# Sharing the second-level weight combinations between GpSimd and VectorE, with the expert mixing moved to other steps

A Trainium2 kernel in Tile, reviewed for correctness before it was run.

## The reference

~~~python
import numpy as np
import jax
import jax.numpy as jnp
def _softmax(x, axis=-1):
    return jax.nn.softmax(x, axis=axis)
def _gelu(x):
    return jax.nn.gelu(x, approximate=True)
def _silu(x):
    return jax.nn.silu(x)
def _sigmoid(x):
    return jax.nn.sigmoid(x)
def _layernorm(x, axis=-1, eps=1e-05):
    m = jnp.mean(x, axis=axis, keepdims=True)
    v = jnp.var(x, axis=axis, keepdims=True)
    return (x - m) / jnp.sqrt(v + eps)
def _scatter_add(tgt, idx, src, axis=0):
    return tgt.at[idx].add(src)
def _segment_sum(src, seg, n):
    return jax.ops.segment_sum(src, seg, n)
kernel_name = 'mk_adaln_ffn_d2_seqx_r2_715063'
def setup_inputs(seed: int=0):
    np.random.seed(seed)
    _w = jnp.asarray
    def _rec_inputs():
        import jax
        import jax.numpy as jnp
        _rk = jax.random.key(seed)
        x = -0.000125 + 0.9999 * jax.random.normal(jax.random.fold_in(_rk, 1), (32, 128, 2048), jnp.float32)
        _lenS = 128 - jax.random.randint(jax.random.fold_in(_rk, 7), (32,), 0, max(1, 128 // 4) + 1, jnp.int32)
        _lenS2 = 128 - jax.random.randint(jax.random.fold_in(_rk, 8), (32,), 0, max(1, 128 // 4) + 1, jnp.int32)
        cond_128 = 0.0061147 + 1.02565 * jax.random.normal(jax.random.fold_in(_rk, 11), (32, 128), jnp.float32)
        fside_S_0 = -0.022604 + 0.987366 * jax.random.normal(jax.random.fold_in(_rk, 12), (128,), jnp.float32)
        return (x, cond_128, fside_S_0)
    x, cond_128, fside_S_0 = _rec_inputs()
    def _L0_cond_setup():
        import jax, jax.numpy as jnp
        import numpy as np
        K = 8
        T = 1.0
        D_EMBD = 128
        IN_C = 128
        OUT_C = 128
        BS = 32
        H = 2048
        HID = 128
        key = jax.random.key(seed)
        ks = jax.random.split(key, 10)
        s = lambda fan_in: 1.0 / np.sqrt(fan_in)
        return {'x': jax.random.normal(ks[0], (BS, IN_C, H), dtype=jnp.float32), 'embedding': jax.random.normal(ks[1], (BS, D_EMBD), dtype=jnp.float32), 'W0': jax.random.normal(ks[2], (D_EMBD, HID), dtype=jnp.float32) * s(D_EMBD), 'b0': jnp.zeros((HID,), dtype=jnp.float32), 'W1': jax.random.normal(ks[3], (HID, HID), dtype=jnp.float32) * s(HID), 'b1': jnp.zeros((HID,), dtype=jnp.float32), 'W2': jax.random.normal(ks[4], (HID, K), dtype=jnp.float32) * s(HID), 'b2': jnp.zeros((K,), dtype=jnp.float32), 'weight': jax.random.normal(ks[5], (K, OUT_C, IN_C, 1), dtype=jnp.float32) * s(IN_C), 'bias_k': jax.random.normal(ks[6], (K, OUT_C), dtype=jnp.float32) * 0.1}
    _L0_cond_all = _L0_cond_setup()
    _L0_cond_in = {k: v for k, v in _L0_cond_all.items() if k in ('W0', 'b0', 'W1', 'b1', 'W2', 'b2', 'weight', 'bias_k')}
    del _L0_cond_all
    def _L0_ffn_setup():
        import jax, jax.numpy as jnp
        import numpy as np
        key = jax.random.key(seed)
        k = jax.random.split(key, 6)
        x = jax.random.normal(k[0], (4, 1024, 2048), jnp.float32)
        W = jax.random.normal(k[1], (2048, 2048), jnp.float32) * 0.02
        bias = jax.random.normal(k[2], (2048,), jnp.float32) * 0.02
        A = jax.random.normal(k[3], (16, 16, 2048), jnp.float32) * 0.02
        Bf = jax.random.normal(k[4], (16, 2048, 16), jnp.float32) * 0.02
        coeffs = jax.random.uniform(k[5], (16,), jnp.float32)
        scales = jnp.full((16,), 0.5, jnp.float32)
        return {'x': x, 'W': W, 'bias': bias, 'A': A, 'Bf': Bf, 'coeffs': coeffs, 'scales': scales}
    _L0_ffn_all = _L0_ffn_setup()
    _L0_ffn_in = {k: v for k, v in _L0_ffn_all.items() if k in ('W', 'bias', 'A', 'Bf', 'coeffs', 'scales')}
    del _L0_ffn_all
    def _L1_cond_setup():
        import jax, jax.numpy as jnp
        import numpy as np
        from jax import lax
        N, C_IN, L = (32, 128, 2048)
        C_OUT, K, GROUPS = (128, 9, 4)
        C_DIM, PAD, STRIDE = (128, 4, 1)
        key = jax.random.key(seed)
        k1, k2, k3, k4, k5 = jax.random.split(key, 5)
        x = jax.random.normal(k1, (N, C_IN, L), dtype=jnp.float32)
        c = jax.random.normal(k2, (N, C_DIM), dtype=jnp.float32)
        weight = jax.random.normal(k3, (C_OUT, C_IN // GROUPS, K), dtype=jnp.float32)
        c_weight = jax.random.normal(k4, (C_OUT, C_DIM), dtype=jnp.float32)
        bias = jax.random.normal(k5, (C_OUT,), dtype=jnp.float32)
        return {'x': x, 'c': c, 'weight': weight, 'c_weight': c_weight, 'bias': bias}
    _L1_cond_all = _L1_cond_setup()
    _L1_cond_in = {k: v for k, v in _L1_cond_all.items() if k in ('weight', 'c_weight')}
    del _L1_cond_all
    def _L1_ffn_setup():
        import jax, jax.numpy as jnp
        import numpy as np
        B, L, H, Dh, M = (4, 1024, 16, 128, 512)
        D = H * Dh
        key = jax.random.key(seed)
        kx, ku, kd, kp = jax.random.split(key, 4)
        x = jax.random.normal(kx, (B, L, D), dtype=jnp.float32)
        up = jax.random.normal(ku, (H, Dh, M), dtype=jnp.float32)
        down = jax.random.normal(kd, (H, M, Dh), dtype=jnp.float32)
        perm = jax.random.permutation(kp, D)
        return {'x': x, 'up': up, 'down': down, 'perm': perm}
    _L1_ffn_all = _L1_ffn_setup()
    _L1_ffn_in = {k: v for k, v in _L1_ffn_all.items() if k in ('up', 'down', 'perm')}
    del _L1_ffn_all
    return {'x': x, 'cond_128': cond_128, 'fside_S_0': fside_S_0, 'L0_cond_W0': _L0_cond_in['W0'], 'L0_cond_b0': _L0_cond_in['b0'], 'L0_cond_W1': _L0_cond_in['W1'], 'L0_cond_b1': _L0_cond_in['b1'], 'L0_cond_W2': _L0_cond_in['W2'], 'L0_cond_b2': _L0_cond_in['b2'], 'L0_cond_weight': _L0_cond_in['weight'], 'L0_cond_bias_k': _L0_cond_in['bias_k'], 'L0_ffn_W': _L0_ffn_in['W'], 'L0_ffn_bias': _L0_ffn_in['bias'], 'L0_ffn_A': _L0_ffn_in['A'], 'L0_ffn_Bf': _L0_ffn_in['Bf'], 'L0_ffn_coeffs': _L0_ffn_in['coeffs'], 'L0_ffn_scales': _L0_ffn_in['scales'], 'L1_cond_weight': _L1_cond_in['weight'], 'L1_cond_c_weight': _L1_cond_in['c_weight'], 'L1_ffn_up': _L1_ffn_in['up'], 'L1_ffn_down': _L1_ffn_in['down'], 'L1_ffn_perm': _L1_ffn_in['perm']}
def reference(x, cond_128, fside_S_0, L0_cond_W0, L0_cond_b0, L0_cond_W1, L0_cond_b1, L0_cond_W2, L0_cond_b2, L0_cond_weight, L0_cond_bias_k, L0_ffn_W, L0_ffn_bias, L0_ffn_A, L0_ffn_Bf, L0_ffn_coeffs, L0_ffn_scales, L1_cond_weight, L1_cond_c_weight, L1_ffn_up, L1_ffn_down, L1_ffn_perm):
    import jax
    import jax.numpy as jnp
    def _L0_cond_ref(x, embedding, W0, b0, W1, b1, W2, b2, weight, bias_k):
        import jax, jax.numpy as jnp
        import numpy as np
        K = 8
        T = 1.0
        D_EMBD = 128
        IN_C = 128
        OUT_C = 128
        BS = 32
        H = 2048
        HID = 128
        h = jax.nn.gelu(embedding @ W0 + b0, approximate=False)
        h = jax.nn.gelu(h @ W1 + b1, approximate=False)
        att = jax.nn.softmax((h @ W2 + b2) / T, axis=-1)
        agg_w = jnp.einsum('bk,koi->boi', att, weight[..., 0])
        agg_b = att @ bias_k
        out = jnp.einsum('boi,bih->boh', agg_w, x) + agg_b[:, :, None]
        return out
    def _L0_ffn_ref(x, W, bias, A, Bf, coeffs, scales):
        import jax, jax.numpy as jnp
        import numpy as np
        out = jnp.einsum('bsd,od->bso', x, W) + bias
        xa = jnp.einsum('bsd,erd->ebsr', x, A)
        w = coeffs * scales
        upd = jnp.einsum('ebsr,eor,e->bso', xa, Bf, w)
        return out + upd
    def _L1_cond_ref(x, c, weight, c_weight, bias):
        import jax, jax.numpy as jnp
        import numpy as np
        from jax import lax
        N, C_IN, L = (32, 128, 2048)
        C_OUT, K, GROUPS = (128, 9, 4)
        C_DIM, PAD, STRIDE = (128, 4, 1)
        out = lax.conv_general_dilated(x, weight, window_strides=(STRIDE,), padding=[(PAD, PAD)], dimension_numbers=('NCH', 'OIH', 'NCH'), feature_group_count=GROUPS)
        ctx = jnp.einsum('nd,od->no', c, c_weight)
        out = out + ctx[:, :, None] + bias[None, :, None]
        return out
    def _L1_ffn_ref(x, up, down, perm):
        import jax, jax.numpy as jnp
        import numpy as np
        B, L, H, Dh, M = (4, 1024, 16, 128, 512)
        D = H * Dh
        b, l, Dm = x.shape
        h, d = (up.shape[0], up.shape[1])
        unperm = jnp.argsort(perm)
        t = x.reshape(b * l, Dm)
        t = t[:, perm]
        t = t.reshape(b * l, h, d)
        t = jnp.einsum('bhd,hdm->bhm', t, up)
        t = jax.nn.gelu(t, approximate=False)
        t = jnp.einsum('bhm,hmd->bhd', t, down)
        t = t.reshape(b * l, h * d)
        t = t[:, unperm]
        out = t.reshape(b, l, Dm)
        return out
    x = x + _L0_ffn_ref(_L0_cond_ref(x, cond_128, L0_cond_W0, L0_cond_b0, L0_cond_W1, L0_cond_b1, L0_cond_W2, L0_cond_b2, L0_cond_weight, L0_cond_bias_k), L0_ffn_W, L0_ffn_bias, L0_ffn_A, L0_ffn_Bf, L0_ffn_coeffs, L0_ffn_scales)
    x = x + _L1_ffn_ref(_L1_cond_ref(x, cond_128, L1_cond_weight, L1_cond_c_weight, fside_S_0), L1_ffn_up, L1_ffn_down, L1_ffn_perm)
    return x
_drawn_inputs = setup_inputs
def setup_inputs(seed=0):
    import zlib
    import numpy as np
    out = dict(_drawn_inputs(seed))
    spreads = {'L0_cond_b0': (0.0, 0.657),
     'L0_cond_b1': (0.0, 0.412),
     'L0_cond_b2': (0.0, 0.372),
     'L0_ffn_scales': (0.5, 0.6)}
    factors = {'L0_ffn_bias': 3.416, 'L0_ffn_coeffs': 5.354}
    for name, (base, spread) in spreads.items():
        noise = np.random.default_rng([zlib.crc32(name.encode()), seed]).standard_normal(out[name].shape)
        drawn = base * np.exp(spread * noise) if base else spread * noise
        out[name] = jnp.asarray(drawn.astype(out[name].dtype))
    for name, factor in factors.items():
        out[name] = (out[name] * factor).astype(out[name].dtype)
    return out
~~~

## The kernel before

This version passed the check below.

Parts that the change does not touch are left out, as marked.

~~~python
from contextlib import ExitStack
import concourse.bass as bass
import concourse.tile as tile
from concourse import mybir
from concourse.masks import make_identity
from concourse._compat import with_exitstack
FP = mybir.dt.float32
I32 = mybir.dt.int32
AF = mybir.ActivationFunctionType
ALU = mybir.AluOpType
AX = mybir.AxisListType
PSUM = bass.MemoryType.PSUM
DRAM = bass.MemoryType.DRAM
P = 128
B = 32
L = 2048
QW = 512
KEXP = 8
GR = 4
GC = 32
TAPS = 9
NPH = 4
NK = 4
NM = QW // NK
NQ = QW // 2
NCH = L // P
NH = 16
MC = 4
GB = 4
NG = B // GB
GT = GB * P
SLOTS = 24
SMALLS = (
    ("cond", B), ("W0", P), ("b0", 1), ("W1", P), ("b1", 1), ("W2", KEXP), ("b2", KEXP),
    ("bias_k", KEXP), ("cw", GR * P), ("fside", GR),
)
ROUNDS = ("P1", "P2", "P6", "P7", "P5", "P3", "P4")
THIRD = ("P2", "P6", "P7", "P5", "P3")
SKIP = (("P2", 3), ("P6", 3), ("P5", 3))
# ... lines 40 to 56 left out
):
    nc = tc.nc
    dram = ctx.enter_context(tc.tile_pool(name="dram", bufs=1, space=DRAM))
    const = ctx.enter_context(tc.tile_pool(name="const", bufs=1))
    agp = ctx.enter_context(tc.tile_pool(name="agp", bufs=2))
    big = ctx.enter_context(tc.tile_pool(name="big", bufs=SLOTS))
    psum = ctx.enter_context(tc.tile_pool(name="psum", bufs=1, space=PSUM))
    banks = [psum.tile([P, QW], FP, name=f"bank{i}", tag=f"bank{i}") for i in range(8)]
    def slot(name, shape=(P, L)):
        return big.tile(list(shape), FP, name=name, tag="s")
    def bank():
        return banks.pop(0)
    def done(*ps):
        banks.extend(ps)
    def halves(t):
        return [t[:, r * NQ : (r + 1) * NQ] for r in range(2)]
    def scratch(name, shape=(P, L)):
        return dram.tile(list(shape), FP, name=name, tag=name)
    hx_d = [scratch(f"hx_d{g}", (L, 2, GT)) for g in range(NG)]
    wb_d = {
        (kh, oh, kc): scratch(f"wb_d{kh}{oh}{kc}")
# ... lines 78 to 82 left out
    tw_d = scratch("tw_d")
    te_d = scratch("te_d", (P, KEXP * P))
    ag_d = [scratch(f"ag_d{i}") for i in range(B // NCH)]
    part_d = {
        (n, g): scratch(f"{n}_d{g}")
        for n in ("s2", "p1", "u1", "u2", "u3", "c00", "c01", "c10", "c11")
        for g in range(NG)
    }
    ident = const.tile([B, B], FP, name="ident", tag="ident")
    make_identity(nc, ident)
    mix = const.tile([P, KEXP, P], FP, name="mix", tag="mix")
    att_bc = const.tile([P, B * KEXP], FP, name="att_bc", tag="att_bc")
    aggb = const.tile([P, B], FP, name="aggb", tag="aggb")
    ctxb = const.tile([P, GR, B], FP, name="ctxb", tag="ctxb")
    ctx34 = const.tile([P, GR, B], FP, name="ctx34", tag="ctx34")
    pos = const.tile([P, NH], I32, name="pos", tag="pos")
    row = const.tile([P, NH], I32, name="row", tag="row")
    orow = const.tile([P, NG, NH], I32, name="orow", tag="orow")
    wsc = const.tile([P, 2], FP, name="wsc", tag="wsc")
    cs = const.tile([P, 4], FP, name="cs", tag="cs")
# ... lines 103 to 111 left out
    def a_scale(h, k0, k1):
        for c in range(2):
            cols = a_sb[h][:, c, :, k0:k1]
            nc.vector.tensor_scalar(cols, cols, wsc[:, c : c + 1], None, ALU.mult)
    def b_load(h, q, o0=0, n=QW):
        i0 = (2 * h + q) * QW + o0
# ... lines 118 to 126 left out
    def w_load(kh, oh, kc):
        t = slot(f"w_{kh}{oh}{kc}", (P, 2, 2, QW))
        nc.sync.dma_start(t.rearrange("p k o c -> p (k o c)"), WT[kh, oh, kc])
        return t
    def w_store(k, t):
        nc.gpsimd.dma_start(wb_d[k], t.rearrange("p k o c -> p (k o c)"))
    def w_make(k, t, between=lambda: None):
        kh, oh, kc = k
        for oi in range(2):
            for ki in range(2):
                pw = bank()
                n = QW // 2 if k == (0, 0, 0) and oi == 0 else QW
                for o0 in range(0, QW, n):
                    for c in range(2):
# ... lines 141 to 145 left out
                done(pw)
                between()
        w_store(k, t)
    def a_combine(kh, tt):
        s = slot(f"sa_{kh}", (P, 4, 4, P))
        x11, x12, x21, x22 = (a_sb[kh][:, c, ki] for ki in range(2) for c in range(2))
        tt(s[:, 0], x21, x22, ALU.add)
        tt(s[:, 1], s[:, 0], x11, ALU.subtract)
        tt(s[:, 2], x11, x21, ALU.subtract)
        tt(s[:, 3], x12, s[:, 1], ALU.subtract)
        return {
            "P1": x11, "P2": x12, "P3": s[:, 3], "P4": x22,
            "P5": s[:, 0], "P6": s[:, 1], "P7": s[:, 2],
        }
    def b_combine(oh, tt):
        t = slot(f"tb_{oh}", (P, 4, QW))
        b11, b12, b21, b22 = (bf_sb[oh][:, c, oi] for c in range(2) for oi in range(2))
        parts = [
            (t[:, 0], b12, b11), (t[:, 1], b22, t[:, 0]), (t[:, 2], b22, b12), (t[:, 3], b21, t[:, 1])
        ]
        def part():
            if parts:
                tt(*parts.pop(0), ALU.subtract)
        return part, {
            "P1": b11, "P2": b21, "P3": b22, "P4": t[:, 3],
            "P5": t[:, 0], "P6": t[:, 1], "P7": t[:, 2],
        }
    def w_make_two(ks, ts, sa, tb):
        pxs, pys, pzs = ([bank() for _ in ks] for _ in range(3))
        def product(n, ps, first, last, ki, oi):
            for (_, _, kc), p, t in zip(ks, ps, ts):
                nc.tensor.matmul(
                    p, lhsT=sa[n][:, kc], rhs=tb[n], start=first, stop=last, skip_group_check=True
                )
                nc.vector.tensor_tensor(t[:, ki, oi], p, t[:, ki, oi], ALU.add)
        product("P1", pxs, True, False, 0, 0)
        product("P2", pzs, True, True, 0, 0)
        done(*pzs)
        product("P6", pxs, False, False, 0, 1)
        product("P5", pys, True, False, 1, 1)
        product("P7", pxs, False, False, 1, 1)
        product("P3", pys, False, True, 0, 1)
        done(*pys)
        product("P4", pxs, False, True, 1, 0)
        done(*pxs)
        for k, t in zip(ks, ts):
            w_store(k, t)
    def row_sums(oh, t):
        for ki in range(2):
            nc.vector.tensor_tensor(wsum[:, oh], wsum[:, oh], t[:, ki], ALU.add)
    def inner_weights(name, ts, between=lambda kc: None):
        t1, t2, t4 = (slot(f"{name}_t{k}", (P, 4, QW)) for k in (1, 2, 4))
        tt = nc.gpsimd.tensor_tensor
        for kc, t in enumerate(ts):
            between(kc)
            b11, b12, b21, b22 = (t[:, ki, oi] for ki in range(2) for oi in range(2))
            tt(t1[:, kc], b12, b11, ALU.subtract)
            tt(t2[:, kc], b22, t1[:, kc], ALU.subtract)
            tt(t4[:, kc], b21, t2[:, kc], ALU.subtract)
        for t in ts:
            tt(t[:, 0, 1], t[:, 1, 1], t[:, 0, 1], ALU.subtract)
        return {
            "t4": t4,
            "P1": [t[:, 0, 0] for t in ts], "P2": [t[:, 1, 0] for t in ts],
            "P3": [t[:, 1, 1] for t in ts], "P7": [t[:, 0, 1] for t in ts],
            "P4": [t4[:, kc] for kc in range(4)], "P5": [t1[:, kc] for kc in range(4)],
            "P6": [t2[:, kc] for kc in range(4)],
        }
    def x_load(g, tp, kh):
        t = slot(f"xt_{g}{tp}{kh}", (P, 2, 2, QW))
        nc.sync.dma_start(t.rearrange("p k s c -> p (k s c)"), xT[g, tp, kh])
        return t
    def part_load(n, g, shape=(P, 2, 2, QW)):
        t = slot(f"{n}_{g}", shape)
        nc.sync.dma_start(t.rearrange("p k s c -> p (k s c)"), part_d[n, g])
        return t
    def part_store(n, g, t, eng=nc.gpsimd):
        eng.dma_start(part_d[n, g], t.rearrange("p k s c -> p (k s c)"))
    def pieces(out, a, b, op):
        for i in range(2):
            for j in range(2):
                nc.gpsimd.tensor_tensor(out[:, i, j], a[:, i, j], b[:, i, j], op)
    def x_loads(r, g):
        return {
            "P1": lambda: [x_load(g, 0, 0)],
            "P2": lambda: [x_load(g, 0, 1)],
            "P6": lambda: [x_load(g, 1, 0), x_load(g, 1, 1), x_load(g, 0, 0)],
            "P7": lambda: [x_load(g, 0, 0), x_load(g, 1, 0)],
            "P5": lambda: [x_load(g, 1, 0), x_load(g, 1, 1)],
            "P4": lambda: [x_load(g, 1, 1)],
            "P3": lambda: [x_load(g, 0, 1), part_load("s2", g)],
        }[r]()
    def x_combine(r, g, ts):
        a = ts[0]
        tt = nc.gpsimd.tensor_tensor
        if r == "P6":
            b, a, c = ts
            pieces(b, b, a, ALU.add)
            pieces(a, b, c, ALU.subtract)
            part_store("s2", g, a)
        if r in ("P7", "P5", "P3"):
            pieces(a, a, ts[1], ALU.add if r == "P5" else ALU.subtract)
        xa[steps.index((r, g))] = a
        s = slot(f"s_{r}{g}", (P, 4, QW))
        a11, a12, a21, a22 = a[:, 0, 0], a[:, 1, 0], a[:, 0, 1], a[:, 1, 1]
        tt(s[:, 0], a21, a22, ALU.add)
        tt(s[:, 1], s[:, 0], a11, ALU.subtract)
        tt(s[:, 2], a11, a21, ALU.subtract)
        tt(s[:, 3], a12, s[:, 1], ALU.subtract)
        return {
            "P1": a11, "P2": a12, "P3": s[:, 3], "P4": a22,
            "P5": s[:, 0], "P6": s[:, 1], "P7": s[:, 2],
        }
    xa = {}
    ADDED = {
        "P1": [(None, "p1")],
        "P2": [("p1", "c00")],
        "P6": [("p1", "u1")],
# ... lines 264 to 267 left out
    }
    def multiply(r, g, lhs, rhs, olds, between):
        px, py, pz = bank(), bank(), bank()
        accs = olds if olds[0] is not None else [slot(f"m_{r}{g}", (P, 2, 2, QW))]
        fresh = set()
        def add(si, oi, ps):
            for acc in accs:
                to = acc[:, si, oi]
                if olds[0] is not None or (si, oi) in fresh:
                    nc.vector.tensor_tensor(to, ps, to, ALU.add)
                else:
                    nc.scalar.copy(to, ps)
            fresh.add((si, oi))
        def product(k, ps, first, last):
            for kc in range(4):
                nc.tensor.matmul(
                    ps, lhsT=lhs[k][:, bass.ts(kc, P)], rhs=rhs[k][kc],
                    start=first and kc == 0, stop=last and kc == 3, skip_group_check=True,
                )
        product("P1", px, True, False)
        add(0, 0, px)
        between(0)
        product("P2", pz, True, True)
        add(0, 0, pz)
        done(pz)
        between(1)
        product("P6", px, False, False)
        add(0, 1, px)
        between(2)
        product("P5", py, True, False)
        add(1, 1, py)
        between(3)
        product("P7", px, False, False)
        add(1, 1, px)
        between(4)
        product("P3", py, False, True)
        add(0, 1, py)
        done(py)
        between(5)
        product("P4", px, False, True)
        add(1, 0, px)
        done(px)
        for (_, new), acc in zip(ADDED[r], accs):
            part_store(new, g, acc, nc.sync)
    def third_weights(name, rhs):
        ops, quarters = [], []
        for i, k in enumerate(("P2", "P4")):
            t = slot(f"{name}_q{i}", (P, 4, 2, NQ))
            q = {"P1": [], "P2": [], "P3": [], "P4": [], "P5": [], "P6": [], "P7": []}
            for kc in range(2):
                (r11, r12), (r21, r22) = (halves(rhs[k][2 * h + kc]) for h in range(2))
                for n, r in zip(q, (r11, r21, r22, t[:, 3, kc], t[:, 0, kc], t[:, 1, kc], t[:, 2, kc])):
                    q[n].append(r)
                if i == 0:
                    tt = nc.gpsimd.tensor_tensor
                    tt(t[:, 0, kc], r12, r11, ALU.subtract)
                    tt(t[:, 1, kc], r22, t[:, 0, kc], ALU.subtract)
                    tt(t[:, 2, kc], r22, r12, ALU.subtract)
                    tt(t[:, 3, kc], r21, t[:, 1, kc], ALU.subtract)
            quarters.append(q)
        (r11, r12), (r21, r22) = (
            [rhs["t4"][:, 2 * h : 2 * h + 2, n * NQ : (n + 1) * NQ] for n in range(2)]
            for h in range(2)
        )
        ops = [
            (t[:, 0], r12, r11), (t[:, 1], r22, t[:, 0]), (t[:, 2], r22, r12), (t[:, 3], r21, t[:, 1])
        ]
        return quarters, ops
    def in_pair(r, g):
        return r in THIRD and (r, g // 2) not in SKIP
    def third_inputs(i, eng):
        (x11, x12), (x21, x22) = (
# ... lines 340 to 343 left out
        tt(t[:, 0], x21, x22, ALU.add)
        tt(t[:, 1], t[:, 0], x11, ALU.subtract)
        tt(t[:, 2], x11, x21, ALU.subtract)
        tt(t[:, 3], x12, t[:, 1], ALU.subtract)
        return {
            "P1": x11, "P2": x12, "P3": t[:, 3], "P4": x22,
            "P5": t[:, 0], "P6": t[:, 1], "P7": t[:, 2],
        }
    def multiply_third(r, g, lhs, rhs, olds, between, quarters, sq):
        px, py = bank(), bank()
        if sq:
            qx, qy, qz = bank(), bank(), bank()
            both = [held.pop(), olds]
        def add(si, oi, ps):
            for acc in olds:
                nc.vector.tensor_tensor(acc[:, si, oi], ps, acc[:, si, oi], ALU.add)
        def product(k, ps, first, last):
            for kc in range(4):
                nc.tensor.matmul(
                    ps, lhsT=lhs[k][:, bass.ts(kc, P)], rhs=rhs[k][kc],
                    start=first and kc == 0, stop=last and kc == 3, skip_group_check=True,
                )
        def quarter(k, ps, first, last, *to):
            if not sq:
                return
            for i, out in enumerate(halves(ps)):
                for kc in range(2):
                    nc.tensor.matmul(
                        out, lhsT=sq[k][:, i, bass.ts(kc, P)], rhs=quarters[i][k][kc],
                        start=first and i == 0 and kc == 0, stop=last and i == 1 and kc == 1,
                        skip_group_check=True,
                    )
            for b, h in to:
                for acc in both[b]:
# ... lines 378 to 380 left out
                    )
        product("P1", px, True, False)
        add(0, 0, px)
        between(0)
        quarter("P1", qx if sq else None, True, False, (0, 0))
        quarter("P2", qz if sq else None, True, True, (0, 0))
        if sq:
            done(qz)
        product("P5", py, True, False)
        add(1, 1, py)
        between(1)
        quarter("P6", qx if sq else None, False, False, (0, 1))
        quarter("P5", qy if sq else None, True, False, (1, 1))
        product("P6", px, False, False)
        add(0, 1, px)
        between(2)
        quarter("P7", qx if sq else None, False, False, (1, 1))
        quarter("P3", qy if sq else None, False, True, (0, 1))
        if sq:
            done(qy)
        product("P3", py, False, True)
        add(0, 1, py)
        done(py)
        between(3)
        quarter("P4", qx if sq else None, False, True, (1, 0))
        if sq:
            done(qx)
        product("P7", px, False, True)
        add(1, 1, px)
        add(1, 0, px)
        done(px)
        between(4)
        between(5)
        if not sq:
            held.append(olds)
            return
        for b, accs in enumerate(both):
            for (_, new), acc in zip(ADDED[r], accs):
                part_store(new, g - 1 + b, acc, nc.sync)
    held = []
    def outer_weights(r, kc):
        def get(d):
            t = slot(f"wo_{r}{kc}", (P, 2, 2, QW))
            nc.sync.dma_start(t.rearrange("p k o c -> p (k o c)"), d)
            return t
        def w(kh, oh):
            return wb_d[kh, oh, kc]
        srcs = {
            "P6": [w(1, 1), w(0, 1), w(0, 0)],
# ... lines 430 to 433 left out
        }[r]
        ts = [get(d) for d in srcs]
        def combine():
            if len(ts) > 1:
                pieces(ts[0], ts[0], ts[1], ALU.subtract)
            if len(ts) > 2:
                pieces(ts[0], ts[0], ts[2], ALU.add)
                nc.gpsimd.dma_start(t2_d[kc], ts[0].rearrange("p k o c -> p (k o c)"))
            return ts[0]
        return combine
    ags = {}
    late, ins, pms, xgs, x1ts, va, vb, hts, open_ = {}, {}, {}, {}, {}, {}, {}, {}, {}
    def mixed_kernel(b, ks):
# ... lines 447 to 449 left out
        for k in ks:
            att = att_bc[:, b * KEXP + k : b * KEXP + k + 1]
            if k == 0:
                nc.vector.tensor_scalar(ag, mix[:, 0], att, None, ALU.mult)
            else:
                nc.vector.scalar_tensor_tensor(ag, mix[:, k], att, ag, ALU.mult, ALU.add)
        if b % NCH == NCH - 1 and ks[-1] == KEXP - 1:
            nc.gpsimd.dma_start(ag_d[b // NCH], ags.pop(b // NCH).rearrange("p b c -> p (b c)"))
    def mix_loads(b):
        g, tp, s = b // GB, b % GB // 2, b % 2
        ag = agp.tile([P, P], FP, name=f"agl_{b}", tag="ag")
        nc.sync.dma_start(ag, ag_d[b // NCH][:, bass.ts(b % NCH, P)])
        u = slot(f"u_{b}", (P, NPH, QW))
        for oh in range(2):
# ... lines 464 to 470 left out
    def mix_bias(b):
        xt = ins[b][1]
        for f in range(NPH):
            nc.gpsimd.tensor_tensor(xt[:, f], xt[:, f], late["fb"][:, f], ALU.add)
    def mix_begin(b):
        pms[b] = [bank() for f in range(NPH)]
        for f, pm in enumerate(pms[b]):
            nc.scalar.mul(pm, late["w1"][:, f], aggb[:, b : b + 1])
    def mix_work(b):
        u, xt, ag = ins.pop(b)
        c, j = divmod(b, 2)
        if j == 0:
            xgs[c] = [slot(f"xg_{c}_{i}", (P, 2, 2, QW)) for i in range(2)]
        for f, pm in enumerate(pms.pop(b)):
            nc.tensor.matmul(
                pm, lhsT=ag, rhs=u[:, f], start=False, stop=True, skip_group_check=True
# ... lines 487 to 522 left out
    def conv_inputs(c, i, part):
# ... lines 524 to 548 left out
        else:
# ... lines 550 to 554 left out
            stt(w5, d[0][:, :, 1:NM], 0.25, w5, ALU.mult, ALU.add)
    def conv_product(ps, k, i, v, first, last):
        for r, (out, rhs) in enumerate(zip(halves(ps), halves(v))):
            w = late["tw"][:, k - 1] if 1 <= k <= 4 else late["te"][:, k // 5]
# ... lines 559 to 571 left out
    def conv_tile(c, i, name):
        return agp.tile([P, QW], FP, name=f"{name}_{c}{i}", tag=name, bufs=1)
# ... lines 574 to 594 left out
    def conv_end(c, i):
        px, q, s, r = open_.pop((c, i))
        y = va[c, i]
        pd = bank()
        conv_product(pd, 5, i, vb[c][:, i, 1], True, True)
        conv_product(px, 0, i, vb[c][:, i, 0], False, True)
        stt = nc.vector.scalar_tensor_tensor
        nc.vector.tensor_tensor(y[:, 1], q, s, ALU.add)
# ... lines 603 to 607 left out
    def conv_rows(c, i):
        if i == 0:
            hts[c] = [rows_tile(f"ht_{c}{h}") for h in range(2)]
        y = va.pop((c, i))
        for k in (1, 2, 3, 0):
            rows(hts[c][k // 2], k % 2, i, y[:, k].rearrange("p (r j m) -> p r j m", r=2, j=2))
        if i == 1:
            for h, t in enumerate(hts.pop(c)):
                store(c, 0, h, t)
    def stage(k, f):
# ... lines 618 to 643 left out
    def third_rest(c, n):
# ... lines 645 to 653 left out
        if n == 8:
            xgs.pop(c)
    ws = []
    t_ring, gl_ring = [], []
# ... lines 658 to 664 left out
    def gather(g, h, t):
        nc.gpsimd.indirect_dma_start(
            out=t.rearrange("p k t -> p (k t)"), out_offset=None,
            in_=hx_d[g].rearrange("l k t -> l (k t)"),
            in_offset=bass.IndirectOffsetOnAxis(ap=row[:, h : h + 1], axis=0),
        )
    def gather_two(k):
        for i in range(2):
            ts[k + i] = t_ring.pop(0)
            gather(*heads[k + i], ts[k + i])
    def ffn_up(g, h, t):
        gl = [gl_ring.pop(0) for m in range(MC)]
        w = ws[h // 2][:, h % 2]
        for m in range(MC):
# ... lines 679 to 683 left out
            done(pu)
        return gl
    def ffn_down(g, h, gl, t):
        pd = bank()
# ... lines 688 to 695 left out
        done(pd)
        nc.gpsimd.indirect_dma_start(
            out=out, out_offset=bass.IndirectOffsetOnAxis(ap=orow[:, g, h : h + 1], axis=0),
            in_=t[:, 1], in_offset=None,
        )
        t_ring.append(t)
    def pair(k):
        t = slot(f"ws{k}", (P, 2, 8 * P))
        nc.sync.dma_start(t.rearrange("p h w -> p (h w)"), ffw[k])
        ws.append(t)
    def late_loads():
        late["tw"] = slot("tw_l", (P, 4, GR, P))
# ... lines 708 to 714 left out
    def small():
        sm = slot("small")
        used = [0]
        def take(rows, cols):
            used[0] += cols
            return sm[0:rows, used[0] - cols : used[0]]
        cond_s, w0, b0s, w1, b1s, w2, b2s, bk, cw, fb = (take(P, n) for _, n in SMALLS)
        nc.scalar.dma_start(sm[:, 0 : used[0]], smalls)
        nc.scalar.dma_start(pos, perm)
        nc.scalar.dma_start(mix, mixT)
        h0, h1 = take(P, B), take(P, B)
        lg, ex, att = (take(B, KEXP) for _ in range(3))
        mx, su, rs = (take(B, 1) for _ in range(3))
        adiag = take(B, B * KEXP)
        ones = take(P, P)
        nc.gpsimd.memset(ones, 1.0)
        yield
        p0 = bank()
# ... lines 733 to 741 left out
        p2 = bank()
        nc.tensor.matmul(p2[:B, :KEXP], lhsT=h1, rhs=w2, start=True, stop=True)
        nc.vector.tensor_tensor(lg, p2[:B, :KEXP], b2s[0:B], ALU.add)
        done(p2)
        nc.vector.tensor_reduce(mx, lg, AX.X, ALU.max)
        nc.vector.tensor_scalar(lg, lg, mx, None, ALU.subtract)
        nc.scalar.activation(ex, lg, AF.Exp)
        nc.vector.tensor_reduce(su, ex, AX.X, ALU.add)
        nc.vector.reciprocal(rs, su)
        nc.vector.tensor_scalar(att, ex, rs, None, ALU.mult)
        nc.vector.tensor_tensor(
            adiag.rearrange("b (c k) -> b c k", k=KEXP),
            ident.unsqueeze(2).to_broadcast([B, B, KEXP]),
            att.unsqueeze(1).to_broadcast([B, B, KEXP]),
            ALU.mult,
        )
        yield
        p3 = bank()
        nc.tensor.matmul(p3[:, : B * KEXP], lhsT=ones[0:B], rhs=adiag, start=True, stop=True)
        nc.vector.tensor_copy(att_bc, p3[:, : B * KEXP])
        done(p3)
        ab = att_bc.rearrange("p (b k) -> p b k", k=KEXP)
        nc.vector.tensor_scalar(aggb, ab[:, :, 0], bk[:, 0:1], None, ALU.mult)
        for k in range(1, KEXP):
            nc.vector.scalar_tensor_tensor(
                aggb, ab[:, :, k], bk[:, k : k + 1], aggb, ALU.mult, ALU.add
            )
        for r in range(GR):
# ... lines 770 to 772 left out
            )
            nc.vector.tensor_scalar(ctxb[:, r], p4[:, :B], fb[:, r : r + 1], None, ALU.add)
            done(p4)
        nc.vector.tensor_scalar(ctx34, ctxb, 0.75, None, ALU.mult)
        nc.vector.tensor_scalar(row, pos, 3, 9, ALU.bitwise_and, ALU.logical_shift_left)
        nc.vector.tensor_scalar(
            orow[:, 0], pos, 0x1FC, None, ALU.bitwise_and
        )
        nc.vector.tensor_scalar(orow[:, 1], pos, 9, None, ALU.logical_shift_right)
        nc.vector.tensor_tensor(row, row, orow[:, 0], ALU.add)
        nc.vector.tensor_tensor(row, row, orow[:, 1], ALU.add)
        for g in range(NG):
            nc.vector.tensor_scalar(orow[:, g], pos, g * L, None, ALU.add)
        yield
        while len(made) < 16:
            yield
        wsq = slot("wsq", (P, NPH, 16, GC))
# ... lines 790 to 808 left out
        yield
        tw, t1 = slot("tw", (P, 4, GR, P)), slot("t1", (P, 4, GR, P))
        nc.sync.dma_start(t1[:, 0:3], toep)
        yield
        yield
        T0, T1, T2 = (t1[:, i] for i in range(3))
        stt = nc.vector.scalar_tensor_tensor
        nc.vector.tensor_tensor(tw[:, 1], T0, T2, ALU.add)
# ... lines 817 to 826 left out
        nc.sync.dma_start(tw_d, tw.rearrange("p k r c -> p (k r c)"))
        yield
        nc.scalar.mul(T0, T0, 0.25)
        nc.scalar.mul(T1, T2, 4.0)
        nc.sync.dma_start(te_d, t1[:, 0:2].rearrange("p k r c -> p (k r c)"))
        yield
    ctx.enter_context(tc.manual_schedule())
    made = []
    blocks = [
        (kh, oh, kc) for kh, oh in ((0, 0), (0, 1), (1, 1), (1, 0)) for kc in range(4)
    ]
    steps = [(r, g) for r in ROUNDS for g in range(NG)]
    warm_up()
    nc.sync.dma_start(cs, coeffs)
    nc.vector.tensor_tensor(wsc, cs[:, 0:2], cs[:, 2:4], ALU.mult)
    a_load(0, 0, 1)
    a_scale(0, 0, 1)
    b_load(0, 0, 0, QW // 2)
    b_load(0, 0, QW // 2, QW // 2)
    b_load(0, 1)
    a_load(0, 1, 4)
    a_scale(0, 1, 4)
    wt = {k: w_load(*k) for k in blocks[0:2]}
    xs = {0: [x_load(0, 0, 0)]}
    for k in blocks[2:4]:
        wt[k] = w_load(*k)
    for q in range(2):
        b_load(1, q)
    for k in blocks[4:6]:
        wt[k] = w_load(*k)
    nc.gpsimd.memset(wsum, 0.0)
    lhs, sa, tb = {}, {}, {}
    sa[0] = a_combine(0, nc.gpsimd.tensor_tensor)
    first = [wt.pop(k) for k in blocks[0:4]]
    part, tb[1] = b_combine(1, nc.vector.tensor_tensor)
    def make_first(kc):
        t = first[kc]
        if kc == 3:
            w_make(blocks[kc], t, part)
        else:
            w_make(blocks[kc], t)
        made.append(blocks[kc])
        if kc == 2:
            lhs[0] = x_combine(*steps[0], xs.pop(0))
        nc.gpsimd.tensor_tensor(wsum[:, 0, 1], wsum[:, 0, 1], t[:, 0, 1], ALU.add)
    rhs = inner_weights("P1", first, make_first)
    a_load(1, 0, 4)
    unsummed, unsummed_first = [], list(first)
    olds = {}
    chain = small()
    nxt, waiting, ts = {}, {}, {}
    heads = [(g, h) for g in range(NG) for h in range(NH)]
    def olds_load(i):
        r, g = steps[i]
        olds[i] = [old and part_load(old, g) for old, _ in ADDED[r]]
    for i, (r, g) in enumerate(steps):
        ri = i // NG
        last_round = ri + 1 == len(ROUNDS)
        if r in THIRD and g == 0:
            quarters, quarter_ops = third_weights(r, rhs)
        if i + 1 < len(steps):
            if i + 1 not in xs:
                xs[i + 1] = x_loads(*steps[i + 1])
            if not last_round:
                lhs[i + 1] = x_combine(*steps[i + 1], xs.pop(i + 1))
                if in_pair(r, g) and g % 2 == 0 and r != "P6":
                    sq = third_inputs(i, nc.gpsimd)
        if i == 0:
            olds_load(0)
        if i + 1 < len(steps) and not last_round:
            olds_load(i + 1)
        ahead = i + 2 < len(steps) and ri > 0 and not last_round
        if ahead and steps[i + 2][0] != "P6":
            xs[i + 2] = x_loads(*steps[i + 2])
        if g == NG - (1 if ri else 2) and ri < len(ROUNDS) - 1:
            nxt = inner_weights(ROUNDS[ri + 1], [nxt[kc] for kc in range(4)])
        if ri == 0:
            ks = blocks[4 + 2 * g : 6 + 2 * g]
            if ks:
                two = [wt.pop(k) for k in ks]
                w_make_two(ks, two, sa[ks[0][0]], tb[ks[0][1]])
                made.extend(ks)
                if g == 1:
                    a_scale(1, 0, 4)
                    sa[1] = a_combine(1, nc.gpsimd.tensor_tensor)
                if g == 3:
                    part, tb[0] = b_combine(0, nc.gpsimd.tensor_tensor)
                    for _ in range(4):
                        part()
                for k, t in zip(ks, two):
                    unsummed.append((k[1], t))
                    if k[:2] == (1, 0):
                        nxt[k[2]] = t
        elif ri + 1 < len(ROUNDS):
            for k, combine in waiting.items():
                nxt[k] = combine()
            waiting = {}
            if 2 <= g < 6:
                waiting[g - 2] = outer_weights(ROUNDS[ri + 1], g - 2)
        if last_round and g == 0:
            late_loads()
        if last_round and g == 2:
            late["te"] = mix.rearrange("p (k r) c -> p k r c", k=2)
            nc.sync.dma_start(mix.rearrange("p k c -> p (k c)"), te_d)
        k0 = 3 * (g - NG)
        if last_round:
            stage(k0, stage_first)
        def between(j):
            b = (ri - 1) * (NG - 2) + g
            if ri > 0 and g < NG - 2 and b < B and j < KEXP // 2:
                mixed_kernel(b, (2 * j, 2 * j + 1))
            if ri == 0 and j == 2:
                for k in blocks[6 + 2 * g : 8 + 2 * g]:
                    wt[k] = w_load(*k)
            if r in THIRD and j < 4 and quarter_ops:
                nc.vector.tensor_tensor(*quarter_ops.pop(0), ALU.subtract)
            if j == 3 and ahead and steps[i + 2][0] == "P6":
                xs[i + 2] = x_loads(*steps[i + 2])
            if ri == 0 and j in (1, 3) and unsummed:
                row_sums(*unsummed.pop())
            if ri == 0 and j == 5 and unsummed_first:
                t = unsummed_first.pop(0)
                tt = nc.vector.tensor_tensor
                tt(wsum[:, 0, 0], wsum[:, 0, 0], t[:, 0, 0], ALU.add)
                tt(wsum[:, 0], wsum[:, 0], t[:, 1], ALU.add)
            if last_round:
                if j == 3 and i + 1 < len(steps):
                    lhs[i + 1] = x_combine(*steps[i + 1], xs.pop(i + 1))
                    olds_load(i + 1)
                if j in (2, 4):
                    stage(k0 + j // 2, stage_first)
                if j % 2:
                    stage_third(k0 + j // 2)
                else:
                    stage(k0 + j // 2, stage_second)
        if in_pair(r, g):
            multiply_third(
                r, g, lhs.pop(i), rhs, olds.pop(i), between, quarters, sq if g % 2 else None
            )
        else:
            multiply(r, g, lhs.pop(i), rhs, olds.pop(i), between)
        xa.pop(i - 1, None)
        if in_pair(r, g) and g % 2 == 0 and r == "P6":
            sq = third_inputs(i, nc.vector)
        next(chain, None)
        if i > 5:
            next(chain, None)
        if last_round and g >= 6:
            pair(g - 6)
        if last_round and g == 7:
            rings()
            gather_two(0)
        if g == NG - 1 and ri + 1 < len(ROUNDS):
            rhs = nxt
            nxt = {}
    before = None
    for k, (g, h) in enumerate(heads):
        if k % 2 == 0 and k + 2 < len(heads):
            gather_two(k + 2)
        stage(k, stage_first)
        if k % 2 == 0 and k // 2 + 2 < NH // 2:
            pair(k // 2 + 2)
        t = ts.pop(k)
        gl = ffn_up(g, h, t)
        stage(k, stage_second)
        if before is not None:
            ffn_down(*before)
        stage_third(k)
        before = (g, h, gl, t)
    ffn_down(*before)
def kernel(**inputs):
# ... lines 998 to 1011 left out
    WT = a["L0_ffn_W"].T[:, order].reshape(2, 2, 4, P, 2, 2, QW)
    xT = a["x"].reshape(NG, 2, 2, P, 2, 2, 4, P)
    down = a["L1_ffn_down"].reshape(NH, MC, P, P).transpose(0, 2, 1, 3).reshape(NH, P, MC * P)
    ffw = np.concatenate([a["L1_ffn_up"], down], axis=2)
    cw1 = a["L1_cond_c_weight"].T.reshape(P, GR, 1, GC)
    smalls = {
# ... lines 1018 to 1023 left out
        "b2": np.tile(a["L0_cond_b2"], (P, 1)),
        "bias_k": a["L0_cond_bias_k"].T[chan],
        "cw": np.tile(cw1, (1, 1, NPH, 1)),
        "fside": np.tile(a["fside_S_0"].reshape(GR, GC).T, (NPH, 1)),
    }
    laid = {
        "x": a["x"][:, chan][:, :, order],
        "xT": xT.transpose(0, 1, 4, 7, 5, 2, 6, 3).reshape(NG, 2, 2, P, L),
        "smalls": np.concatenate([smalls[n].reshape(P, w) for n, w in SMALLS], axis=1),
        "mixT": a["L0_cond_weight"][..., 0].transpose(2, 0, 1)[:, :, chan],
# ... lines 1034 to 1043 left out
    }
    nc = bacc.Bacc("TRN2", target_bir_lowering=False, num_devices=1)
    arrays, args = {}, []
    for name, v in laid.items():
        v = np.ascontiguousarray(v)
        arrays[f"in_{name}"] = v
        args.append(
            nc.dram_tensor(f"in_{name}", v.shape, mybir.dt.from_np(v.dtype), kind="ExternalInput").ap()
        )
    args.append(nc.dram_tensor("out_0", (NG * L, GT), FP, kind="ExternalOutput").ap())
    with tile.TileContext(nc) as tc:
        adaln_ffn_kernel(tc, *args)
    r = run_bass_kernel_spmd(nc, [arrays], core_ids=[0])
    o = r.results[0]["out_0"].reshape(NG, L, GB, P)
    return np.ascontiguousarray(o.transpose(0, 2, 3, 1)).reshape(B, P, L)
~~~

## The change

At the end of each outer round, the Winograd weight sums for the next round ran entirely on GpSimd. The change keeps the first two contraction chunks there and hands the other two to VectorE, two subtractions at each of the first four `between` points of step g = 7. The list that already fed the quarter-weight subtractions to VectorE becomes a general `vector_ops` queue. Outside the last round, the per-sample kernel mixing moves from g = 0..5 to g = 1..6, away from the steps that carry quarter-weight work.

~~~diff
--- before.py
+++ after.py
@@ -192,20 +192,29 @@
             w_store(k, t)
     def row_sums(oh, t):
         for ki in range(2):
             nc.vector.tensor_tensor(wsum[:, oh], wsum[:, oh], t[:, ki], ALU.add)
-    def inner_weights(name, ts, between=lambda kc: None):
+    def inner_weights(name, ts, between=lambda kc: None, shared=False):
         t1, t2, t4 = (slot(f"{name}_t{k}", (P, 4, QW)) for k in (1, 2, 4))
-        tt = nc.gpsimd.tensor_tensor
+        ops = []
         for kc, t in enumerate(ts):
             between(kc)
             b11, b12, b21, b22 = (t[:, ki, oi] for ki in range(2) for oi in range(2))
-            tt(t1[:, kc], b12, b11, ALU.subtract)
-            tt(t2[:, kc], b22, t1[:, kc], ALU.subtract)
-            tt(t4[:, kc], b21, t2[:, kc], ALU.subtract)
-        for t in ts:
-            tt(t[:, 0, 1], t[:, 1, 1], t[:, 0, 1], ALU.subtract)
-        return {
+            ops += [(t1[:, kc], b12, b11), (t2[:, kc], b22, t1[:, kc]), (t4[:, kc], b21, t2[:, kc])]
+            if shared:
+                ops.append((b12, b22, b12))
+            else:
+                for o in ops:
+                    nc.gpsimd.tensor_tensor(*o, ALU.subtract)
+                ops = []
+        if shared:
+            for o in ops[:8]:
+                nc.gpsimd.tensor_tensor(*o, ALU.subtract)
+            ops = ops[8:]
+        else:
+            for t in ts:
+                nc.gpsimd.tensor_tensor(t[:, 0, 1], t[:, 1, 1], t[:, 0, 1], ALU.subtract)
+        return ops, {
             "t4": t4,
             "P1": [t[:, 0, 0] for t in ts], "P2": [t[:, 1, 0] for t in ts],
             "P3": [t[:, 1, 1] for t in ts], "P7": [t[:, 0, 1] for t in ts],
             "P4": [t4[:, kc] for kc in range(4)], "P5": [t1[:, kc] for kc in range(4)],
@@ -868,23 +877,21 @@
         made.append(blocks[kc])
         if kc == 2:
             lhs[0] = x_combine(*steps[0], xs.pop(0))
         nc.gpsimd.tensor_tensor(wsum[:, 0, 1], wsum[:, 0, 1], t[:, 0, 1], ALU.add)
-    rhs = inner_weights("P1", first, make_first)
+    _, rhs = inner_weights("P1", first, make_first)
     a_load(1, 0, 4)
     unsummed, unsummed_first = [], list(first)
     olds = {}
     chain = small()
-    nxt, waiting, ts = {}, {}, {}
+    nxt, waiting, ts, vector_ops = {}, {}, {}, []
     heads = [(g, h) for g in range(NG) for h in range(NH)]
     def olds_load(i):
         r, g = steps[i]
         olds[i] = [old and part_load(old, g) for old, _ in ADDED[r]]
     for i, (r, g) in enumerate(steps):
         ri = i // NG
         last_round = ri + 1 == len(ROUNDS)
-        if r in THIRD and g == 0:
-            quarters, quarter_ops = third_weights(r, rhs)
         if i + 1 < len(steps):
             if i + 1 not in xs:
                 xs[i + 1] = x_loads(*steps[i + 1])
             if not last_round:
@@ -898,9 +905,13 @@
         ahead = i + 2 < len(steps) and ri > 0 and not last_round
         if ahead and steps[i + 2][0] != "P6":
             xs[i + 2] = x_loads(*steps[i + 2])
         if g == NG - (1 if ri else 2) and ri < len(ROUNDS) - 1:
-            nxt = inner_weights(ROUNDS[ri + 1], [nxt[kc] for kc in range(4)])
+            vector_ops, nxt = inner_weights(
+                ROUNDS[ri + 1], [nxt[kc] for kc in range(4)], shared=ri > 0
+            )
+        if r in THIRD and g == 0:
+            quarters, vector_ops = third_weights(r, rhs)
         if ri == 0:
             ks = blocks[4 + 2 * g : 6 + 2 * g]
             if ks:
                 two = [wt.pop(k) for k in ks]
@@ -931,16 +942,17 @@
         k0 = 3 * (g - NG)
         if last_round:
             stage(k0, stage_first)
         def between(j):
-            b = (ri - 1) * (NG - 2) + g
-            if ri > 0 and g < NG - 2 and b < B and j < KEXP // 2:
+            b = (ri - 1) * (NG - 2) + g - (not last_round)
+            if ri > 0 and g - (not last_round) in range(NG - 2) and b < B and j < KEXP // 2:
                 mixed_kernel(b, (2 * j, 2 * j + 1))
             if ri == 0 and j == 2:
                 for k in blocks[6 + 2 * g : 8 + 2 * g]:
                     wt[k] = w_load(*k)
-            if r in THIRD and j < 4 and quarter_ops:
-                nc.vector.tensor_tensor(*quarter_ops.pop(0), ALU.subtract)
+            for o in vector_ops[: len(vector_ops) // (4 - j) if j < 4 else 0]:
+                nc.vector.tensor_tensor(*o, ALU.subtract)
+                vector_ops.remove(o)
             if j == 3 and ahead and steps[i + 2][0] == "P6":
                 xs[i + 2] = x_loads(*steps[i + 2])
             if ri == 0 and j in (1, 3) and unsummed:
                 row_sums(*unsummed.pop())
~~~

## The check

The check is the build for the chip, then a run in the instruction-level simulator with its race detector on. The run must end, and the outputs must be finite and agree with the reference within bounds. The ways it can end:

A. it passes
B. a data race: two accesses to the same memory (SBUF, PSUM or DRAM) that nothing orders, a PSUM bank conflict among them
C. a semaphore race: a wait that different increments can meet, or an increment or clear that is not ordered with a wait and can change what the wait sees
D. deadlock or hang: instructions wait on each other for ever, whether the build finds the cycle, the simulator stops, or the run times out
E. NaN or inf turns up in an output or on the way
F. wrong values: finite, but they differ from the reference by more than the check allows
G. a read of memory that was never written or still holds another tile's data, or an access out of bounds
H. the build refuses the kernel: no space, an operand or instruction that the hardware rules do not allow, or a check of the builder such as low-precision accumulation
I. the chip stops the program with an error

## The review, before the run

**Arithmetic order: safe.** Each chunk queues t1, t2, t4, then `(b12, b22, b12)`, so b12 is overwritten only after t1 has read it. The unshared path keeps its old order.

**Queue drain: safe.** Eight operations drain 2, 2, 2, 2 through `len(vector_ops) // (4 - j)`, and four quarter operations drain 1, 1, 1, 1. The slice is a copy, and `remove(o)` always meets `o` itself at the front. The queue is empty before `third_weights` replaces it at the next g = 0.

**Mixing coverage: safe.** Rounds 1 to 5 give b = 0..29 at g = 1..6. The last round gives 30 and 31 at g = 0 and 1, before `mix` is reloaded at g = 2.

**Races, PSUM, shapes, numerics: safe.** Tile orders the two writers of t1/t2/t4 against PE. PSUM bank use is unchanged. All operands start at partition 0, and the fp32 subtractions are the same ones.

**Slots: the doubtful part.** Everything large shares tag "s" with `SLOTS = 24`, and first writes take slots in code order. The old code already names more than 24 live tiles in code order at the end of round P7. That works because GpSimd or the sync queue can wait for a slot while PE and VectorE finish the current step and release tiles. The change makes VectorE depend on late allocations in the middle of a step. Under `manual_schedule` VectorE should keep its written order, so a blocked `vector_ops` entry also holds back the PSUM additions behind it.

Round P7, g = 7 (i = 31) is a third-level step, since ("P7", 3) is not in `SKIP`. VectorE reaches `between(0)` and must write `t1[:, 2]`. PE can run ahead through P1, quarters P1 and P2, and product P5. It then stops, because quarter P6 accumulates in `qx`, which VectorE has not yet read. That progress frees the x tile of step 30 and the old t1. Tiles still held and allocated ahead of the new t1:
- current weights: 4 blocks, t2, t4 = 6
- quarter weights: 2
- x and s of step 31, and `sq`: 3
- accumulators of steps 30 (`held`) and 31: 2
- x and s of step 32: 2
- `olds_load(32)`: 2, taking P5 to update two partial sums (that table is partly hidden)
- `xs[33]`: 2
- `nxt` blocks: 4
- mixing buffer: 1

The sum is 24, so the new t1 is the 25th. The remaining releases need PE and VectorE to go further into step 31, and VectorE waits for t1. That is a cycle.

The shifted mixing meets a similar squeeze. The second mixing buffer (b = 16) is now first written at P7, g = 5, an odd third-level step, where it used to start at g = 4. At that point:
- rhs 7, quarters 2, x/s/`sq` 3, accumulators 2
- next x/s 2, next accumulator 1, `xs[31]` 2
- `nxt` 3, `waiting[3]` 2

That is again 24 before the buffer, even with the x tile of step 28 released. At g = 4 the old code needed 23 including the buffer.

The other round ends fit by the same count: P2 21, P6 23, P5 24. P3 reaches exactly 24, since PE frees the old t2 before t4 is needed.

**What could save it.** Some allocation lines are hidden. If the scheduler lets ready VectorE additions pass a blocked subtraction, the cycle disappears. The margin for the new t1 is a single slot.

**Least trusted place:** VectorE's first writes in `between(0)` during round P7, which need slots that only the rest of the same step can free.

Chances: A 36%, B 2%, C 1%, D 54%, E 1%, F 2%, G 1%, H 3%, I 0%.

Forecast: D.

## The result

The version deadlocked.

~~~text
DeadlockException: Deadlock detected!
Tile P5_t1_2783 (needed by I-2786, InstTensorTensor from kernel.py::211) is waiting for a slot of tag 's' of pool 'big' (bufs=24); all of that tag's slots are held by P7_q0_2272, P7_q1_2281, P7_t2_2198, P7_t4_2199, ags_16_2641, s_P50_2770, s_P77_2712, sq_30_2717, u1_0_2775, u1_6_2622, u1_7_2722, u2_0_2777, wo_P50_2418, wo_P51_2475, wo_P52_2574, wo_P53_2632, wo_P70_1794, wo_P71_1863, wo_P72_1964, wo_P73_2033, xt_010_2724, xt_110_2779, xt_111_2781, xt_700_2624.
If the tiles on a line above must be live at the same time, raise bufs= for their tag or give some of them another tag.
  line 1066, in kernel: with tile.TileContext(nc) as tc:
~~~

## The repair

A later version passed the same check. Against the failing version:

~~~diff
--- before.py
+++ after.py
@@ -187,39 +187,30 @@
         product("P3", pys, False, True, 0, 1)
         done(*pys)
         product("P4", pxs, False, True, 1, 0)
         done(*pxs)
         for k, t in zip(ks, ts):
             w_store(k, t)
     def row_sums(oh, t):
         for ki in range(2):
             nc.vector.tensor_tensor(wsum[:, oh], wsum[:, oh], t[:, ki], ALU.add)
-    def inner_weights(name, ts, between=lambda kc: None, shared=False):
+    def inner_weights(name, ts, between=lambda kc: None):
         t1, t2, t4 = (slot(f"{name}_t{k}", (P, 4, QW)) for k in (1, 2, 4))
-        ops = []
+        tt = nc.gpsimd.tensor_tensor
         for kc, t in enumerate(ts):
             between(kc)
             b11, b12, b21, b22 = (t[:, ki, oi] for ki in range(2) for oi in range(2))
-            ops += [(t1[:, kc], b12, b11), (t2[:, kc], b22, t1[:, kc]), (t4[:, kc], b21, t2[:, kc])]
-            if shared:
-                ops.append((b12, b22, b12))
-            else:
-                for o in ops:
-                    nc.gpsimd.tensor_tensor(*o, ALU.subtract)
-                ops = []
-        if shared:
-            for o in ops[:8]:
-                nc.gpsimd.tensor_tensor(*o, ALU.subtract)
-            ops = ops[8:]
-        else:
-            for t in ts:
-                nc.gpsimd.tensor_tensor(t[:, 0, 1], t[:, 1, 1], t[:, 0, 1], ALU.subtract)
-        return ops, {
+            tt(t1[:, kc], b12, b11, ALU.subtract)
+            tt(t2[:, kc], b22, t1[:, kc], ALU.subtract)
+            tt(t4[:, kc], b21, t2[:, kc], ALU.subtract)
+        for t in ts:
+            tt(t[:, 0, 1], t[:, 1, 1], t[:, 0, 1], ALU.subtract)
+        return {
             "t4": t4,
             "P1": [t[:, 0, 0] for t in ts], "P2": [t[:, 1, 0] for t in ts],
             "P3": [t[:, 1, 1] for t in ts], "P7": [t[:, 0, 1] for t in ts],
             "P4": [t4[:, kc] for kc in range(4)], "P5": [t1[:, kc] for kc in range(4)],
             "P6": [t2[:, kc] for kc in range(4)],
         }
     def x_load(g, tp, kh):
         t = slot(f"xt_{g}{tp}{kh}", (P, 2, 2, QW))
         nc.sync.dma_start(t.rearrange("p k s c -> p (k s c)"), xT[g, tp, kh])
@@ -872,51 +863,49 @@
         t = first[kc]
         if kc == 3:
             w_make(blocks[kc], t, part)
         else:
             w_make(blocks[kc], t)
         made.append(blocks[kc])
         if kc == 2:
             lhs[0] = x_combine(*steps[0], xs.pop(0))
         nc.gpsimd.tensor_tensor(wsum[:, 0, 1], wsum[:, 0, 1], t[:, 0, 1], ALU.add)
-    _, rhs = inner_weights("P1", first, make_first)
+    rhs = inner_weights("P1", first, make_first)
     a_load(1, 0, 4)
     unsummed, unsummed_first = [], list(first)
     olds = {}
     chain = small()
-    nxt, waiting, ts, vector_ops = {}, {}, {}, []
+    nxt, waiting, ts = {}, {}, {}
     heads = [(g, h) for g in range(NG) for h in range(NH)]
     def olds_load(i):
         r, g = steps[i]
         olds[i] = [old and part_load(old, g) for old, _ in ADDED[r]]
     for i, (r, g) in enumerate(steps):
         ri = i // NG
         last_round = ri + 1 == len(ROUNDS)
         if i + 1 < len(steps):
             if i + 1 not in xs:
                 xs[i + 1] = x_loads(*steps[i + 1])
             if not last_round:
                 lhs[i + 1] = x_combine(*steps[i + 1], xs.pop(i + 1))
+                if r in THIRD and g == 0:
+                    quarters, quarter_ops = third_weights(r, rhs)
                 if in_pair(r, g) and g % 2 == 0 and r != "P6":
                     sq = third_inputs(i, nc.gpsimd)
         if i == 0:
             olds_load(0)
         if i + 1 < len(steps) and not last_round:
             olds_load(i + 1)
         ahead = i + 2 < len(steps) and ri > 0 and not last_round
         if ahead and steps[i + 2][0] != "P6":
             xs[i + 2] = x_loads(*steps[i + 2])
         if g == NG - (1 if ri else 2) and ri < len(ROUNDS) - 1:
-            vector_ops, nxt = inner_weights(
-                ROUNDS[ri + 1], [nxt[kc] for kc in range(4)], shared=ri > 0
-            )
-        if r in THIRD and g == 0:
-            quarters, vector_ops = third_weights(r, rhs)
+            nxt = inner_weights(ROUNDS[ri + 1], [nxt[kc] for kc in range(4)])
         if ri == 0:
             ks = blocks[4 + 2 * g : 6 + 2 * g]
             if ks:
                 two = [wt.pop(k) for k in ks]
                 w_make_two(ks, two, sa[ks[0][0]], tb[ks[0][1]])
                 made.extend(ks)
                 if g == 1:
                     a_scale(1, 0, 4)
                     sa[1] = a_combine(1, nc.gpsimd.tensor_tensor)
@@ -937,27 +926,27 @@
         if last_round and g == 0:
             late_loads()
         if last_round and g == 2:
             late["te"] = mix.rearrange("p (k r) c -> p k r c", k=2)
             nc.sync.dma_start(mix.rearrange("p k c -> p (k c)"), te_d)
         k0 = 3 * (g - NG)
         if last_round:
             stage(k0, stage_first)
         def between(j):
-            b = (ri - 1) * (NG - 2) + g - (not last_round)
-            if ri > 0 and g - (not last_round) in range(NG - 2) and b < B and j < KEXP // 2:
+            g0 = g - (not last_round)
+            b = (ri - 1) * (NG - 2) + g0
+            if ri > 0 and 0 <= g0 < NG - 2 and b < B and j < KEXP // 2:
                 mixed_kernel(b, (2 * j, 2 * j + 1))
             if ri == 0 and j == 2:
                 for k in blocks[6 + 2 * g : 8 + 2 * g]:
                     wt[k] = w_load(*k)
-            for o in vector_ops[: len(vector_ops) // (4 - j) if j < 4 else 0]:
-                nc.vector.tensor_tensor(*o, ALU.subtract)
-                vector_ops.remove(o)
+            if r in THIRD and j < 4 and quarter_ops:
+                nc.vector.tensor_tensor(*quarter_ops.pop(0), ALU.subtract)
             if j == 3 and ahead and steps[i + 2][0] == "P6":
                 xs[i + 2] = x_loads(*steps[i + 2])
             if ri == 0 and j in (1, 3) and unsummed:
                 row_sums(*unsummed.pop())
             if ri == 0 and j == 5 and unsummed_first:
                 t = unsummed_first.pop(0)
                 tt = nc.vector.tensor_tensor
                 tt(wsum[:, 0, 0], wsum[:, 0, 0], t[:, 0, 0], ALU.add)
                 tt(wsum[:, 0], wsum[:, 0], t[:, 1], ALU.add)
~~~

## Which parts matter

Each of these was run through the same check:

- only the part of the repair at lines 899 to 899 (from `if in_pair(r, g) and g % 2 == 0 and r != "P6":`) of the failing version: deadlocked, as before
- the repair without its part at lines 881 to 886 (from `_, rhs = inner_weights("P1", first, make_first)`) of the failing version: was refused by the build ("ValueError: too many values to unpack (expected 2) /   line 1056, in kernel: adaln_ffn_kernel(tc, *args) /   line 872, in adaln_ffn_kernel: _, rhs = inner_weights("P1", first, make_first)")

## Why

The message names tile P5_t1_2783 and an instruction at line 211. Counting from the hunk header `+192`, line 211 is `nc.gpsimd.tensor_tensor(*o, ALU.subtract)` under `if shared:`, and the first of `ops[:8]` is the first write of t1. The name comes from `ROUNDS[ri + 1]`, so ri = 3 and g = 7. This is step 31, the last of round P7. ("P7", 3) is not in `SKIP` and g is odd, so the step runs `multiply_third` with quarters.

The code order in step 31 is as follows:
1. The inputs of step 32 are combined (s_P50, xt_010).
2. Its partial sums are loaded (u1_0, u2_0).
3. The inputs of step 33 are loaded (xt_110, xt_111).
4. GpSimd first writes P5_t1; this is the waiter.
5. `multiply_third` issues the products, and `between(0)` gives VectorE `t1[:, 2]` and `t2[:, 2]`.

The waiter stands after the first writes of all 24 holders. Many of the holders' last reads stand after it, in step 31's products.

In the old code, by reading, only GpSimd needed that slot within step 31. PE and VectorE could finish the step and release tiles. In the failing version VectorE also needs P5_t1, right after `add(0, 0, px)`. It cannot write a tile that has no slot, and the PSUM additions queued behind that write stand still.

PE can still run quarters P1 and P2 and product P5. Quarter P6 accumulates in `qx`, which VectorE has not yet read, so PE stops there. The holder list fits this point. P7_t1, last read by product P5, is absent, while P7_t2, last read by product P6, is still held.

The 24 holders are:
- wo_P70 to wo_P73, P7_t2, P7_t4: 6
- P7_q0, P7_q1: 2
- xt_700, s_P77, sq_30: 3
- u1_6, u1_7: 2
- xt_010, s_P50: 2
- u1_0, u2_0: 2
- xt_110, xt_111: 2
- wo_P50 to wo_P53: 4
- ags_16: 1

GpSimd is itself blocked at the waiter, so it cannot reach the `pieces` of `x_combine` for step 33 that would release xt_111. The cycle is closed. P5_t1 waits for tiles that PE and VectorE must finish with. VectorE waits for P5_t1, and PE waits for VectorE.

By reading, the lines of the repair that take this cycle away are those that drop `shared`, `ops` and `vector_ops`. All of `inner_weights` is on GpSimd again, and VectorE's list holds only quarter operations. The same values are computed, and VectorE no longer needs the late slot during step 31, so this circular wait is gone and not merely hidden.

The `g0` lines only rewrite the mixing condition. They select the same b at the same steps, so the shifted mixing stays in the passing version. ags_16 would hold a slot at step 31 under either placement.

The repair also moves the `third_weights` call ahead of `third_inputs`. Its inserted lines alone deadlocked as before. That run kept the later call too, so it shows only that the insertion does not suffice. The other run failed on `_, rhs = inner_weights(...)`, which is only a mismatch of return values.

Dropping `shared` without moving `third_weights` was not run, so whether the new place is also needed is not settled. The message names only the GpSimd waiter; that VectorE and PE stand still is read from the code and the holder list.

## On a chip

No program reaches the chip, because the error is raised at `with tile.TileContext(nc) as tc:`, before `run_bass_kernel_spmd`. By the reading above, the circular wait is real and not a checker's caution, and the Trainium skill's "Debugging Trainium Hangs" names an unsatisfiable set of dependencies or semaphore waits as a usual cause of a kernel hang. That this code would hang if it were emitted with these waits is inferred, not run.

## The review in hindsight

The forecast was right, and so was the place. The deciding step was the slot count at round P7, g = 7. Its groups add up to 24, the tool lists the same 24 tiles, and the review also foresaw that the old t1 would be gone and that PE would stop before quarter P6.

Two details were off. "VectorE's first writes in `between(0)`" is not the allocation: in code order the first write of t1 is GpSimd's, under `if shared:`, and that is the waiter in the message. The review never said that GpSimd is held as well. That matters, because otherwise its `pieces` for step 33 would have released xt_111.

"The shifted mixing meets a similar squeeze" did not end in a deadlock. ags_16 holds a slot in the failing run, and the repaired version passes with the same shift. The count of 24 left out a release visible in `x_combine`: `pieces(a, a, ts[1], ...)` comes before `s = slot(...)`, so GpSimd can finish with the second x tile of step 31 without a new slot. That this is what freed the slot is inferred, not run.

## What to carry to other kernels

When work moves from one engine to another, ask which slots its output tiles wait for and which engine must run on to free them. A late allocation was harmless while only GpSimd waited for it, and it closed a cycle once VectorE had to write the same tile in the middle of the step whose remaining part releases the slots. Count the live tiles of the tag at that point, take off the releases that engines still free to run can make, and do not count on releases that stand behind the wait on a blocked engine.
